# A change to a kernel

A Trainium2 kernel in raw Bass. Each change is traced through the code before it is run; then its result is given, and at the end why.

## The inputs

From the reference program:

~~~python
kernel_name = 'mk_vit_tower_d2_tok_img512_r4_47bc6d'
~~~

The reference program's inputs, by name, type and shape:

~~~text
x: float32 [128, 3, 176, 208]
L0_tok_W: float32 [128, 768]
L0_tok_b: float32 [128]
L0_tok_cls_token: float32 [1, 1, 128]
L0_tok_pos_emb: float32 [1, 144, 1]
L0_attn_ln_w: float32 [128]
L0_attn_ln_b: float32 [128]
L0_attn_in_proj_w: float32 [768, 128]
L0_attn_in_proj_b: float32 [768]
L0_attn_conv_w: float32 [256, 1, 4]
L0_attn_conv_b: float32 [256]
L0_attn_delta_w: float32 [256, 128]
L0_attn_delta_b: float32 [256]
L0_attn_state_mix: float32 [256]
L0_attn_skip_scale: float32 [256]
L0_attn_out_proj_w: float32 [128, 256]
L0_attn_out_proj_b: float32 [128]
L0_ffn_mr_w: float32 [3, 128, 128]
L0_ffn_mr_b: float32 [3, 128]
L0_ffn_mv_w: float32 [3, 128, 128]
L0_ffn_mv_b: float32 [3, 128]
L0_ffn_mv_alpha: float32 [3]
L0_ffn_gate_w: float32 [128, 8]
L0_ffn_gate_b: float32 [8]
L0_ffn_e_w1: float32 [8, 128, 512]
L0_ffn_e_b1: float32 [8, 512]
L0_ffn_e_w2: float32 [8, 512, 128]
L0_ffn_e_b2: float32 [8, 128]
L0_ffn_ln1_g: float32 [128]
L0_ffn_ln1_b: float32 [128]
L0_ffn_ln2_g: float32 [128]
L0_ffn_ln2_b: float32 [128]
L0_ffn_ln3_g: float32 [128]
L0_ffn_ln3_b: float32 [128]
L1_attn_w_qkv: float32 [128, 384]
L1_attn_b_qkv: float32 [384]
L1_attn_w_out: float32 [128, 128]
L1_attn_b_out: float32 [128]
L1_ffn_Wg: float32 [128, 16]
L1_ffn_bg: float32 [16]
L1_ffn_We: float32 [16, 128, 128]
L1_ffn_be: float32 [16, 128]
~~~

## The kernel

This version passes the check below. Parts that the changes do not touch are left out, as marked.

~~~python
from contextlib import ExitStack
import numpy as np
import concourse.bass as bass
from concourse import mybir
F32 = mybir.dt.float32
I32 = mybir.dt.int32
BF16 = mybir.dt.bfloat16
ALU = mybir.AluOpType
ACT = mybir.ActivationFunctionType
AX_X = mybir.AxisListType.X
D = 128
PATCH = 16
CHANNELS = 3
KC = CHANNELS * PATCH * PATCH // 128
GW, GH = 176 // PATCH, 208 // PATCH
NPATCH = GW * GH
S = NPATCH + 1
IMGS = 4
T = IMGS * S
T2 = T // 2
G = 96
NG = T // G
E = 8
# ... lines 24 to 32 left out
KW = 96
KPAD = 224
NWIN = (NQB + 1) // 2
# ... lines 36 to 98 left out
    return where, np.concatenate([np.asarray(v, np.float32) for v in parts.values()], axis=1)
def build(nc, images, a):
    tokens, REGION, NB = sizes(images)
    ITERS = images // (2 * IMGS)
# ... lines 103 to 106 left out
    with ExitStack() as ctx:
        def sem(name):
            return ctx.enter_context(nc.semaphore(name))
        def sems(name):
            return [sem(f"{name}{s}") for s in range(2)]
        def sb(name, shape, dt=F32, where=ctx):
            return where.enter_context(nc.sbuf_tensor(name, shape, dt))
# ... lines 114 to 117 left out
        P = [[ctx.enter_context(nc.psum_tensor(f"psum{s}{k}", [128, 2, 512], F32)) for k in range(2)]
             for s in range(2)]
        def pv(s, k):
            return P[s][k][:, :, 0:T2]
        def two(ap):
            return ap.rearrange("p (g n) -> p g n", g=2)
        def four(ap):
            return ap.rearrange("p (m n) -> p m n", m=IMGS)
# ... lines 126 to 133 left out
        def C(name):
            o, n = cw[name]
            return cst[:, o:o + n]
        def R(name):
            o, n = rw[name]
            return crow[:, o:o + n]
        def V(name, k=0):
            o, n = COLS[name]
            return col[:, o + k:o + k + 1]
# ... lines 143 to 145 left out
        slots = sb("slots", [G, ITERS * 4 * NG])
        weights = sb("weights", [G, ITERS * 4 * NG])
        out_rows = sb("out_rows", [G, ITERS * 4 * NG])
        chosen = sb("chosen", [G, E])
# ... lines 150 to 152 left out
        prep = sem("prep")
        prep_act = sem("prep_act")
        prep_pe = sem("prep_pe")
        consts_ready = sem("consts_ready")
# ... lines 157 to 162 stand in the diff
        def ln_pe(pe, s, src, k):
            for g in range(2):
                last = nc.tensor.matmul(P[s][1][:, g, 0:T2], C("center"), two(src)[:, g, :], start=True, stop=True)
            last.then_inc(centered[s], 1)
# ... lines 167 to 171 left out
        def ln_act_square(act, s, sq, k):
            act.wait_ge(centered[s], k + 1)
            nc.scalar.activation(two(sq), pv(s, 1), ACT.Square).then_inc(squared[s], 1)
        def ln_act_rstd(act, s, r, k, kr):
            act.wait_ge(variance[s], k + 1)
            nc.scalar.activation(two(r), pv(s, 0), ACT.Ln, bias=eps_col[:, 0:1]).then_inc(logvar[s], 1)
            act.wait_ge(logvar[s], kr + 1)
            nc.scalar.activation(r, r, ACT.Exp, scale=-0.5).then_inc(rstd[s], 1)
# ... lines 180 to 183 left out
        w_out = sb("w_out", [128, 2, D], F32, mem_a)
# ... lines 185 to 189 left out
        taps = sb("taps", [128, 8], F32, mem_a)
        conv_b = sb("conv_b", [128, 2], F32, mem_a)
        decay = sb("decay", [128, 2], F32, mem_a)
# ... lines 193 to 198 left out
        xin = pair("xin", [128, KC, IMGS * NPATCH])
        h0, sq, ra, rb = pair("h0", [128, T]), pair("sq", [128, T]), pair("ra", [128, T]), pair("rb", [128, T])
        xn1, xn2, res = pair("xn1", [128, T]), pair("xn2", [128, T]), pair("res", [128, T])
        unit = [[sb(f"unit{s}{u}", [128, T], F32, mem_a) for u in range(8)] for s in range(2)]
        zproj = [[sb(f"zproj{s}{c}", [128, T], F32, mem_a) for c in range(2)] for s in range(2)]
        pj = [[sb(f"pj{s}{c}", [128, IMGS, S + 3], F32, mem_a) for c in range(2)] for s in range(2)]
        acc = [[sb(f"acc{s}{c}", [128, T], F32, mem_a) for c in range(2)] for s in range(2)]
        h1, x2 = pair("h1", [128, T]), pair("x2", [128, T])
        pool2, pool4 = pair("pool2", [128, T // 2]), pair("pool4", [128, T // 4])
        rows = pair("rows", [G, NG, D])
        logit, lmask, cand = pair("logit", [G, NG, E]), pair("lmask", [G, NG, E]), pair("cand", [G, NG, E])
        pick1, pick2, picks = pair("pick1", [G, NG, E]), pair("pick2", [G, NG, E]), pair("picks", [G, NG, E])
        top1, top2, best = pair("top1", [G, NG]), pair("top2", [G, NG]), pair("best", [G, NG])
        wexp, wsum = pair("wexp", [G, NG]), pair("wsum", [G, NG])
# ... lines 213 to 223 stand in the diff
        mv_done, gelu_done = sems("mv_done"), sems("gelu_done")
        x2_stored, logits_done = sems("x2_stored"), sems("logits_done")
        turned, rows_ready, route_step = sems("turned"), sems("rows_ready"), sems("route_step")
        wexp_done, rank_done, slots_ready, scattered = (sems("wexp_done"), sems("rank_done"), sems("slots_ready"),
                                                        sems("scattered"))
# ... lines 229 to 240 stand in the diff
                src = a[src]
# ... lines 242 to 258 stand in the diff
        NLOADS = 10
        def a_prep_vector(v):
            n = [0]
            def step(ins):
                n[0] += 1
                ins.then_inc(prep, 1)
# ... lines 265 to 283 left out
                step(v.tensor_scalar(conv_b[:, c:c + 1], V("conv_b", c), V("skip", c), 2.0, ALU.mult, ALU.mult))
# ... lines 285 to 313 left out
        def a_prep_scalar(act):
            act.wait_ge(loaded, 16 * NLOADS)
            o, _ = COLS["state_mix"]
            nc.scalar.activation(decay[:], col[:, o:o + 2], ACT.Tanh, scale=0.5).then_inc(prep_act, 1)
            act.wait_ge(consts_ready, 1)
            nc.scalar.activation(alpha[:], alpha[:], ACT.Exp).then_inc(prep_act, 1)
        def a_prep_tensor(pe):
            pe.wait_ge(loaded, 16 * NLOADS)
            for u in range(8):
                last = nc.tensor.matmul(P[0][0][:, 0, u:u + 1], w_in[:, u, :], V("ln_b"), start=True, stop=True)
            last.then_inc(prep_pe, 1)
# ... lines 325 to 368 stand in the diff
                    for g in range(2):
                        dst = P[s][0][:, g, 0:T2]
                        nc.tensor.matmul(dst, w_mr[:, 0, :], two(x0[s][:])[:, g, :], start=True, stop=False)
                        nc.tensor.matmul(dst, w_mr[:, 1, :], two(pool2[s][:])[:, g, :].unsqueeze(2)
                                         .to_broadcast([128, T2 // 2, 2]), start=False, stop=False)
# ... lines 374 to 396 left out
                for s in range(2):
                    pe.wait_ge(ffn_step[s], FFN * i + 11)
                    for g in range(NG):
                        last = nc.tensor.matmul(P[s][0][0:G, 0, g * E:(g + 1) * E], x2[s][:, g * G:(g + 1) * G],
                                                w_gate[:], start=True, stop=True)
                    last.then_inc(logits_done[s], 1)
                    for g in range(NG):
# ... lines 404 to 428 stand in the diff
                    nc.scalar.activation(two(rb[s][:]), pv(s, 0), ACT.Ln, bias=eps_col[:, 1:2], scale=1.0 + EPS
                                         ).then_inc(logvar[s], 1)
                    act.wait_ge(logvar[s], RSA * i + 1)
# ... lines 432 to 437 stand in the diff
                        half = u not in DRIVE
                        ins = nc.scalar.activation(two(unit[s][u][:]), pv(s, u % 2), ACT.Tanh,
# ... lines 440 to 446 stand in the diff
                for n in (1, 2):
                    for s in range(2):
# ... lines 449 to 454 stand in the diff
                        nc.scalar.activation(two(view[s][k][:]), pv(s, k % 2), ACT.Gelu_apprx_tanh,
                                             bias=V("mv_b", k)).then_inc(gelu_done[s], 1)
                act.preload_act_table_set("natural_log_exp_and_others")
                for s in range(2):
                    ln_act_square(act, s, sq[s][:], LNA * i + 3)
                for s in range(2):
# ... lines 461 to 526 stand in the diff
                    v.tensor_tensor(two(x0[s][:]), pv(s, 1), two(ra[s][:]), ALU.mult).then_inc(ffn_step[s], 1)
                for s in range(2):
                    v.wait_ge(ffn_step[s], FFN * i + 1)
# ... lines 530 to 535 left out
                for s in range(2):
                    v.wait_ge(mr_done[s], i + 1)
                    v.scalar_tensor_tensor(out=two(pre[s][:]), in0=pv(s, 0), scalar=mr_bias[:, 0:1],
                                           in1=two(x0[s][:]), op0=ALU.add, op1=ALU.add).then_inc(ffn_step[s], 1)
# ... lines 540 to 543 left out
                for s in range(2):
                    v.wait_ge(ffn_step[s], FFN * i + 5)
                    v.tensor_scalar(x1[s][:], x1[s][:], V("ln1_b"), None, ALU.add).then_inc(ffn_step[s], 1)
                for k in range(3):
                    for s in range(2):
                        v.wait_ge(gelu_done[s], 3 * i + k + 1)
                        if k:
                            v.wait_ge(ffn_step[s], FFN * i + 6 + k)
                        v.scalar_tensor_tensor(out=pre[s][:], in0=view[s][k][:], scalar=alpha[:, k:k + 1],
                                               in1=(pre if k else x1)[s][:], op0=ALU.mult, op1=ALU.add
# ... lines 554 to 567 stand in the diff
            done = [[0, 0]]
            def both(make):
                n = done[0][0]
                for s in range(2):
                    if n:
                        v.wait_ge(route_step[s], ROUTE * i + n)
                    make(s).then_inc(route_step[s], 1)
                done[0][0] += 1
            for s in range(2):
                v.wait_ge(logits_done[s], i + 1)
                v.tensor_tensor(logit[s][:], P[s][0][0:G, 0, 0:NG * E].rearrange("p (g e) -> p g e", e=E),
                                RR("gate_b")[0:G, :].unsqueeze(1).to_broadcast([G, NG, E]), ALU.add
                                ).then_inc(route_step[s], 1)
            done[0][0] = 1
            for top, pick, src in ((top1, pick1, logit), (top2, pick2, lmask)):
# ... lines 583 to 586 left out
                both(lambda s: v.tensor_tensor(pick[s][:], cand[s][:], over_e(best[s][:]), ALU.is_equal))
                if top is top1:
                    both(lambda s: v.scalar_tensor_tensor(out=lmask[s][:], in0=pick1[s][:], scalar=-3e38,
                                                          in1=logit[s][:], op0=ALU.mult, op1=ALU.add))
# ... lines 591 to 596 stand in the diff
            def at(tile, s, choice):
                return tile[:, bass.DynSlice(i * 4 * NG + s * 2 * NG + choice * NG, NG)]
# ... lines 599 to 638 stand in the diff
                    for choice in range(2):
                        for g in range(NG):
                            n = choice * NG + g
                            pool.indirect_dma_start(
# ... lines 643 to 648 stand in the diff
        mem_b = ExitStack()
        WCOLS = FF + FC * D + FC + 1
        w_blk = pair("w_blk", [128, WCOLS], F32, mem_b)
# ... lines 652 to 665 left out
        w_landed, r_landed, block_stored = sems("w_landed"), sems("r_landed"), sems("block_stored")
        in_turned, xt_ready, hid_done, hid_ready = (sems("in_turned"), sems("xt_ready"), sems("hid_done"),
                                                    sems("hid_ready"))
        y_done, yt_ready, out_turned, rows_out_ready = (sems("y_done"), sems("yt_ready"), sems("out_turned"),
                                                        sems("rows_out_ready"))
# ... lines 671 to 673 left out
        def b_sync(sp):
            sp.wait_ge(table_ready, 1)
            for s in range(2):
                sp.wait_ge(scattered[s], 16 * 2 * NG * ITERS)
# ... lines 678 to 686 left out
            def load(n, s, k, first):
                if not first:
                    hold(sp, yt_ready[s], k)
                e = sp.value_load(table[0:1, bass.DynSlice(NB + n, 1)], min_val=0, max_val=E - 1)
                sp.dma_start(w_blk[s][:], a["w_exp"][bass.DynSlice(e * 128, 128), :]).then_inc(w_landed[s], 16)
                r = sp.value_load(table[0:1, bass.DynSlice(n, 1)], min_val=0, max_val=E * REGION)
                sp.dma_start(rows_in[s][:].rearrange("p c d -> p (c d)"),
                             expert_in[bass.DynSlice(r, BLK), :].rearrange("(p c) d -> p (c d)", c=CB)
                             ).then_inc(r_landed[s], 16)
# ... lines 696 to 709 left out
        def b_tensor(pe):
            pe.wait_ge(chosen_new, 2 * ITERS)
            for s in range(2):
                pe.wait_ge(rows_ready[s], 2 * ITERS)
                pe.wait_ge(slots_ready[s], ITERS)
            nc.tensor.matmul(YB[0][:, 0:E], C("ones")[0:G, :], chosen[:], start=True, stop=True).then_inc(count_done, 1)
# ... lines 716 to 773 left out
        def b_vector(v):
            n = [0]
            def chain(ins):
                n[0] += 1
                ins.then_inc(table_step, 1)
# ... lines 779 to 802 left out
            chain(v.tensor_tensor(shift[:], shift[:], R("first"), ALU.subtract))
# ... lines 804 to 867 left out
        h_landed, choice_step, gathered = sems("h_landed"), sems("choice_step"), sems("gathered")
        moe_done, trunk_step = sems("moe_done"), sems("trunk_step")
        qk_done, qk_ready = sems("qk_done"), sems("qk_ready")
        val_done, val_ready, qdiag_ready = sems("val_done"), sems("val_ready"), sems("qdiag_ready")
        scores_done, min_ready, ex_ready = sems("scores_done"), sems("min_ready"), sems("ex_ready")
        soft_step = sems("soft_step")
        ext_done, ext_ready, pv_done, own_ready = sems("ext_done"), sems("ext_ready"), sems("pv_done"), sems("own_ready")
        att_ready, proj_done = sems("att_ready"), sems("proj_done")
        bias_done = sem("bias_done")
        tail_step, router_pe, pick_step, pick_exp = (sems("tail_step"), sem("router_pe"), sem("pick_step"),
                                                     sem("pick_exp"))
        gate_ready, wsel_landed = sem("gate_ready"), sems("wsel_landed")
        last_done, out_step, out_stored = sems("last_done"), sems("out_step"), sems("out_stored")
# ... lines 881 to 887 left out
        PICK = 9
        ITEMS = [(u, s) for u in range(NU) for s in range(2)]
        def item(j):
# ... lines 891 to 898 stand in the diff
            tail(0)
            trunk(1)
            if ITERS > 2:
                with eng.Fori(1, ITERS - 1) as i:
# ... lines 903 to 907 left out
        def c_sync(sp):
            for dst, src in ((w_qkv, "w_qkv"), (w_att, "w_att"), (w_g, "w_g")):
                sp.dma_start(dst[:], a[src]).then_inc(loaded_c, 16)
            def load(n):
                for s in range(2):
                    sp.dma_start(h1c[s][:], h1_dram[:, a_range(n, s)]).then_inc(h_landed[s], 16)
                    sp.dma_start(x2c[s][:], x2_dram[:, a_range(n, s)]).then_inc(h_landed[s], 16)
# ... lines 915 to 938 left out
            for s in range(2):
                sp.wait_ge(out_stored[s], 16 * ITERS)
        def c_pool(pool):
            for s in range(2):
                pool.wait_ge(block_stored[s], 16 * (NB // 2))
            def gather(n, s, k):
                pool.indirect_dma_start(
                    out=ycho[s][:, k, :], out_offset=None, in_=expert_out[:, :],
# ... lines 947 to 952 stand in the diff
                    if u >= 2:
                        pool.wait_ge(scores_done[s], NU * i + u - 1)
                    pool.tensor_tensor(
                        qdiag[s][u % 2][:],
                        qs[s][:, u * UB * QB:(u + 1) * UB * QB].rearrange("p (b q) -> p b q", b=UB).unsqueeze(2)
                        .to_broadcast([128, UB, HEADS, QB]),
# ... lines 959 to 971 stand in the diff
                    gather(0, s, k)
            c_steps(pool, lambda n: None, attention, lambda i: None)
        def c_tensor(pe):
# ... lines 975 to 977 left out
            nc.tensor.matmul(P[1][1][:, 1, 0:1], w_att[:], V("v_b"), start=True, stop=True).then_inc(bias_done, 1)
            def moe(n, fresh):
                for s in range(2):
                    pe.wait_ge(gathered[s], 16 * 2 * NG * (n + 1))
                    pe.wait_ge(choice_step[s], 2 * n + 2)
                    if not fresh:
                        pe.wait_ge(logvar[s], RS0 + LNC * n)
                    for g in range(NG):
                        dst = P[s][0][:, g // 3, (g % 3) * G:(g % 3 + 1) * G]
# ... lines 987 to 990 left out
                    last.then_inc(moe_done[s], 1)
# ... lines 992 to 1032 left out
            def last_layer(q):
                pe.wait_ge(pick_step, PICK * (q + 1))
                nc.tensor.matmul(P[1][1][:, 0, 0:NI], C("ones")[0:NI, :], gdiag[:], start=True, stop=True
                                 ).then_inc(router_pe, 1)
                for s in range(2):
                    pe.wait_ge(wsel_landed[s], 16 * IMGS * (q + 1))
# ... lines 1039 to 1044 left out
            def attention(i, last, more):
                def scores(u, s):
                    pe.wait_ge(qdiag_ready[s], NU * i + u + 1)
                    if u == 1 and last:
                        pe.wait_ge(out_step[s], (IMGS + 1) * (i - 1) + IMGS)
# ... lines 1050 to 1052 left out
                    for b in range(UB):
                        n = u * UB + b
                        m, qb = n // NQB, n % NQB
                        done = nc.tensor.matmul(bank[:, b * KW:(b + 1) * KW],
# ... lines 1057 to 1059 left out
                    done.then_inc(scores_done[s], 1)
                def turn(u, s):
                    pe.wait_ge(soft_step[s], SOFT * (NU * i + u + 1))
                    for b in range(UB):
                        done = nc.tensor.transpose(P[s][0][0:KW, 1, b * 128:(b + 1) * 128], ex[s][u % 2][:, b, :],
                                                   C("ident"))
                    done.then_inc(ext_done[s], 1)
                def values(u, s):
# ... lines 1068 to 1071 left out
                    while b < UB:
# ... lines 1073 to 1075 left out
                        done = nc.tensor.matmul(P[s][1][:, 0, b * 128:(b + c) * 128], val[s][:, m * NWIN + j, :],
# ... lines 1077 to 1079 left out
                    done.then_inc(pv_done[s], 1)
# ... lines 1081 to 1094 left out
                for s in range(2):
                    pe.wait_ge(att_ready[s], NU * (i + 1))
                    for g in range(2):
                        done = nc.tensor.matmul(P[s][0][:, g, 0:T2], w_att[:], two(att[s][:])[:, g, :],
                                                start=True, stop=True)
                    done.then_inc(proj_done[s], 1)
# ... lines 1101 to 1113 left out
            for s in range(2):
                pe.wait_ge(tail_step[s], TAIL * ITERS)
            nc.tensor.matmul(P[0][0][0:NI, 0, 0:E2], means[:], w_g[:], start=True, stop=True).then_inc(router_pe, 1)
            last_layer(ITERS - 1)
        def c_scalar(act):
# ... lines 1119 to 1140 left out
            def attention(i, last, more):
                def exps(u, s):
                    act.wait_ge(min_ready[s], NU * i + u + 1)
                    for b in range(UB):
                        done = nc.scalar.activation(ex[s][u % 2][:, b, :], score_bank(u, s)[:, b * KW:(b + 1) * KW],
# ... lines 1146 to 1158 left out
            def pick(i):
# ... lines 1160 to 1171 left out
        def c_vector(v):
# ... lines 1173 to 1212 left out
            def gates(q):
                v.wait_ge(router_pe, 2 * q + 2)
                v.tensor_copy(gate_bc[:], P[1][1][:, 0, 0:NI]).then_inc(gate_ready, 1)
# ... lines 1216 to 1222 left out
            def residual(q, s):
                v.wait_ge(out_step[s], (IMGS + 1) * q + IMGS)
# ... lines 1225 to 1271 left out
            def tail(i):
# ... lines 1273 to 1276 left out
                for s in range(2):
                    v.wait_ge(rstd[s], RS0 + LNC * i + 3)
                    v.tensor_tensor(two(xm[s][:]), pv(s, 1), two(rc[s][:]), ALU.mult).then_inc(tail_step[s], 1)
# ... lines 1280 to 1301 left out
        def c_pick(v, i):
            done = [0]
            def step(ins):
                ins.then_inc(pick_step, 1)
                done[0] += 1
            def settle():
                v.wait_ge(pick_step, PICK * i + done[0])
# ... lines 1309 to 1354 left out
def kernel(**inputs):
# ... lines 1356 to 1360 left out
    def chunks(w, n):
        return w.reshape(n, 128)
    x = f["x"].reshape(steps, IMGS, CHANNELS, GW, PATCH, GH, PATCH).transpose(0, 2, 4, 6, 1, 3, 5)
    x = x.reshape(steps, KC, 128, IMGS * NPATCH).transpose(0, 2, 1, 3)
# ... lines 1365 to 1372 stand in the diff
        "conv_b": f["L0_attn_conv_b"].reshape(2, 128).T, "state_mix": f["L0_attn_state_mix"].reshape(2, 128).T,
        "skip": f["L0_attn_skip_scale"].reshape(2, 128).T, "out_b": f["L0_attn_out_proj_b"], "tok_b": f["L0_tok_b"],
        "cls": f["L0_tok_cls_token"], "mr_b": f["L0_ffn_mr_b"].T, "ln1_g": f["L0_ffn_ln1_g"],
        "ln1_b": f["L0_ffn_ln1_b"], "mv_b": f["L0_ffn_mv_b"].T, "ln2_g": f["L0_ffn_ln2_g"],
# ... lines 1377 to 1408 left out
~~~

## The check

Each version is built for the chip and then run in the instruction-level simulator with its race detector on. The run must end, and the outputs must be finite and agree with the reference within bounds. A version can fail by a data race, a semaphore race, a deadlock, NaN or inf, wrong values, a read of memory that it has not written, or a refusal by the build. The simulator fills memory that was never written with NaN and refuses most reads of bytes that still belong to an earlier tile. The race detector takes semaphore waits and drains, with what follows from them, as order. Queue order serves between TensorE's matmuls and transposes, except in the row-tile case below; on another engine it does not order a compute instruction's write after an earlier compute instruction's read, whatever the distance. It also counts as data races, when nothing orders them, two engines on one PSUM bank and 32-partition quadrant, reads included; two matmuls from different row tiles of one tiling mode into one bank and quadrant; and two Pool instructions in which different Q7 cores both read or both write the same 16 partitions, the cores being counted from each operand's start partition. A wait on an engine's compute instruction covers its earlier compute instructions. Most reads of SBUF or PSUM bytes last written under another tensor's name are refused, padding included.

## Change 1, to the kernel above

~~~diff
--- before.py
+++ after.py
@@ -157,6 +157,8 @@
         centered, squared, variance = sems("centered"), sems("squared"), sems("variance")
         logvar, rstd, normed = sems("logvar"), sems("rstd"), sems("normed")
         held = {"sync": sem("held_sync"), "pool": sem("held_pool")}
+        def first(n):
+            return isinstance(n, int) and n == 0
         def hold(eng, s, value):
             eng.wait_ge(s, value)
             eng.sem_inc(held["pool" if eng is nc.gpsimd else "sync"], 1)
@@ -213,11 +215,11 @@
         newly = pair("newly", [G, E])
         slot = pair("slot", [G, 2 * NG])
         slot_i = pair("slot_i", [G, 2 * NG], I32)
-        DELTA, DRIVE, PROJ, GATE = (0, 1), (2, 3), (4, 5), (6, 7)
+        PROJ, DELTA, DRIVE, GATE = (0, 3), (1, 4), (2, 5), (6, 7)
         x_landed, tok_done, embedded = sems("x_landed"), sems("tok_done"), sems("embedded")
         res_done = sems("res_done")
         unit_done, unit_act = sems("unit_done"), sems("unit_act")
-        delta_step = sems("delta_step")
+        delta_ready, drive_ready = sems("delta_ready"), sems("drive_ready")
         mix_step = sems("mix_step")
         out_done, h1_ready, h1_stored = sems("out_done"), sems("h1_ready"), sems("h1_stored")
         ffn_step, mr_done = sems("ffn_step"), sems("mr_done")
@@ -229,12 +231,18 @@
         chosen_new = sem("chosen_new")
         LNA = 4
         RSA = LNA + 1
-        MIX = 11
+        CONV, STATES = 5, IMGS + 2
+        MIX = 2 * (CONV + STATES)
         FFN = 11
         x0, x1, view = xn1, xn2, [[unit[s][u] for u in (0, 1, 2)] for s in range(2)]
         pre = rb
         def a_range(i, s):
             return bass.DynSlice((2 * i + s) * T, T)
+        def a_steps(eng, step):
+            step(0, True)
+            with eng.Fori(1, ITERS - 1) as i:
+                step(i, True)
+            step(ITERS - 1, False)
         def a_sync(sp):
             for dst, src in ((cst, "cst"), (crow, "crow"), (col, "col"), (row, "row"), (w_tok, "w_tok"),
                              (w_in, "w_in"), (w_out, "w_out"), (w_mr, "w_mr"), (w_mv, "w_mv"), (w_gate, "w_gate")):
@@ -242,17 +250,23 @@
                 if src.shape[0] == 1:
                     src = src.to_broadcast([128, src.shape[1]])
                 sp.dma_start(dst[:], src).then_inc(loaded, 16)
-            with sp.Fori(0, ITERS) as i:
-                for s in range(2):
-                    hold(sp, tok_done[s], i)
-                    sp.dma_start(xin[s][:], a["x"][bass.DynSlice(2 * i + s, 1)].rearrange("o p k n -> (o p) k n")
+            def load(n):
+                for s in range(2):
+                    if not first(n):
+                        hold(sp, tok_done[s], 2 * n)
+                    sp.dma_start(xin[s][:], a["x"][bass.DynSlice(2 * n + s, 1)].rearrange("o p k n -> (o p) k n")
                                  ).then_inc(x_landed[s], 16)
+            def step(i, more):
+                if more:
+                    load(i + 1)
                 for s in range(2):
                     hold(sp, h1_ready[s], i + 1)
                     sp.dma_start(h1_dram[:, a_range(i, s)], h1[s][:]).then_inc(h1_stored[s], 16)
                 for s in range(2):
                     hold(sp, ffn_step[s], FFN * i + 11)
                     sp.dma_start(x2_dram[:, a_range(i, s)], x2[s][:]).then_inc(x2_stored[s], 16)
+            load(0)
+            a_steps(sp, step)
             for s in range(2):
                 sp.wait_ge(h1_stored[s], 16 * ITERS)
                 sp.wait_ge(x2_stored[s], 16 * ITERS)
@@ -325,44 +339,70 @@
         def a_tensor(pe):
             a_prep_tensor(pe)
             pe.wait_ge(consts_ready, 2)
-            with pe.Fori(0, ITERS) as i:
-                for s in range(2):
-                    pe.wait_ge(x_landed[s], 16 * i + 16)
-                    pe.wait_ge(slots_ready[s], i)
+            def embed(n):
+                for s in range(2):
+                    pe.wait_ge(x_landed[s], 16 * n + 16)
+                    if not first(n):
+                        pe.wait_ge(unit_act[s], 8 * n - 1)
                     for g in range(2):
                         for k in range(KC):
                             last = nc.tensor.matmul(P[s][0][:, g, 0:2 * NPATCH], w_tok[:, k, :],
                                                     xin[s][:, k, g * 2 * NPATCH:(g + 1) * 2 * NPATCH],
                                                     start=(k == 0), stop=(k == KC - 1))
-                    last.then_inc(tok_done[s], 1)
+                        last.then_inc(tok_done[s], 1)
+            def ranks(i):
+                for s in range(2):
+                    pe.wait_ge(route_step[s], ROUTE * i + 13)
+                    if s or not first(i):
+                        pe.wait_ge(chosen_new, 2 * i + s)
+                    dst = P[s][1][0:G, 1, 0:NG * E].rearrange("p (g e) -> p g e", e=E)
+                    nc.tensor.matmul(dst, C("before")[0:G, :], picks[s][:], start=True, stop=False)
+                    for g in range(NG - 1):
+                        nc.tensor.matmul(dst[:, g + 1:NG, :], C("ones")[0:G, 0:G],
+                                         picks[s][:, g:g + 1, :].to_broadcast([G, NG - 1 - g, E]),
+                                         start=False, stop=False)
+                    nc.tensor.matmul(dst, C("ones")[0:G, 0:G], chosen[:].unsqueeze(1).to_broadcast([G, NG, E]),
+                                     start=False, stop=True).then_inc(rank_done[s], 1)
+            def step(i, more):
                 for s in range(2):
                     pe.wait_ge(embedded[s], 2 * i + 2)
-                    pe.wait_ge(rows_ready[s], 2 * i)
+                    if not first(i):
+                        pe.wait_ge(rows_ready[s], 2 * i)
                     ln_pe(pe, s, h0[s][:], LNA * i)
                 for s in range(2):
+                    if not first(i):
+                        pe.wait_ge(route_step[s], ROUTE * (i - 1) + 1)
                     ln_pe_var(pe, s, sq[s][:], LNA * i)
                 for u in range(8):
+                    if u == 1 and not first(i):
+                        ranks(i - 1)
                     for s in range(2):
                         if u == 0:
                             pe.wait_ge(normed[s], 2 * i + 2)
+                        if u == 1 and not first(i):
+                            pe.wait_ge(route_step[s], ROUTE * (i - 1) + 16)
                         if u >= 2:
                             pe.wait_ge(unit_act[s], 8 * i + u - 1)
                         for g in range(2):
                             last = nc.tensor.matmul(P[s][u % 2][:, g, 0:T2], w_in[:, u, :], two(xn2[s][:])[:, g, :],
                                                     start=True, stop=True)
                         last.then_inc(unit_done[s], 1)
-                for s in range(2):
-                    pe.wait_ge(mix_step[s], 2 * MIX * (i + 1))
+                if more:
+                    embed(i + 1)
+                for s in range(2):
+                    pe.wait_ge(mix_step[s], MIX * (i + 1))
                     pe.wait_ge(unit_act[s], 8 * i + 8)
                     for g in range(2):
                         for c in range(2):
-                            last = nc.tensor.matmul(P[s][0][:, g, 0:T2], w_out[:, c, :], two(acc[s][c][:])[:, g, :],
+                            last = nc.tensor.matmul(P[s][1][:, g, 0:T2], w_out[:, c, :], two(acc[s][c][:])[:, g, :],
                                                     start=(c == 0), stop=(c == 1))
                     last.then_inc(out_done[s], 1)
                 for s in range(2):
                     pe.wait_ge(h1_ready[s], i + 1)
                     ln_pe(pe, s, h1[s][:], LNA * i + 1)
                 for s in range(2):
+                    if more:
+                        pe.wait_ge(embedded[s], 2 * i + 4)
                     ln_pe_var(pe, s, sq[s][:], LNA * i + 1)
                 for s in range(2):
                     pe.wait_ge(ffn_step[s], FFN * i + 3)
@@ -404,25 +444,23 @@
                         last = nc.tensor.transpose(P[s][1][0:G, g // 4, (g % 4) * 128:(g % 4 + 1) * 128],
                                                    x2[s][:, g * G:(g + 1) * G], C("ident"))
                     last.then_inc(turned[s], 1)
-                for s in range(2):
-                    pe.wait_ge(route_step[s], ROUTE * i + 13)
-                    pe.wait_ge(chosen_new, 2 * i + s)
-                    dst = P[s][0][0:G, 1, 0:NG * E].rearrange("p (g e) -> p g e", e=E)
-                    nc.tensor.matmul(dst, C("before")[0:G, :], picks[s][:], start=True, stop=False)
-                    for g in range(NG - 1):
-                        nc.tensor.matmul(dst[:, g + 1:NG, :], C("ones")[0:G, 0:G],
-                                         picks[s][:, g:g + 1, :].to_broadcast([G, NG - 1 - g, E]),
-                                         start=False, stop=False)
-                    nc.tensor.matmul(dst, C("ones")[0:G, 0:G], chosen[:].unsqueeze(1).to_broadcast([G, NG, E]),
-                                     start=False, stop=True).then_inc(rank_done[s], 1)
+            embed(0)
+            a_steps(pe, step)
+            ranks(ITERS - 1)
         ROUTE = 25
         def a_scalar(act):
             a_prep_scalar(act)
             act.wait_ge(consts_ready, 2)
             act.preload_act_table_set("natural_log_exp_and_others")
-            with act.Fori(0, ITERS) as i:
+            def second_weight(i):
+                for s in range(2):
+                    act.wait_ge(route_step[s], ROUTE * i + 14)
+                    nc.scalar.activation(wexp[s][:], wexp[s][:], ACT.Exp).then_inc(wexp_done[s], 1)
+            def step(i, more):
                 for s in range(2):
                     ln_act_square(act, s, sq[s][:], LNA * i)
+                if not first(i):
+                    second_weight(i - 1)
                 for s in range(2):
                     act.wait_ge(variance[s], LNA * i + 1)
                     nc.scalar.activation(two(ra[s][:]), pv(s, 0), ACT.Ln, bias=eps_col[:, 0:1]).then_inc(logvar[s], 1)
@@ -432,6 +470,7 @@
                     nc.scalar.activation(ra[s][:], ra[s][:], ACT.Exp, scale=-0.5).then_inc(rstd[s], 1)
                     act.wait_ge(logvar[s], RSA * i + 2)
                     nc.scalar.activation(rb[s][:], rb[s][:], ACT.Exp, scale=-0.5).then_inc(rstd[s], 1)
+                act.preload_act_table_set("gelu_apprx_tanh_and_others")
                 for u in range(8):
                     for s in range(2):
                         act.wait_ge(unit_done[s], 8 * i + u + 1)
@@ -440,7 +479,7 @@
                                                    bias=(in_half if half else in_bias)[:, u:u + 1],
                                                    scale=0.5 if half else 1.0)
                         if u in PROJ:
-                            ins = nc.scalar.activation(two(zproj[s][u - PROJ[0]][:]), pv(s, u % 2), ACT.Identity,
+                            ins = nc.scalar.activation(two(zproj[s][PROJ.index(u)][:]), pv(s, u % 2), ACT.Identity,
                                                        bias=in_bias[:, u:u + 1])
                         ins.then_inc(unit_act[s], 1)
                 act.preload_act_table_set("natural_log_exp_and_others")
@@ -449,6 +488,7 @@
                         ln_act_square(act, s, sq[s][:], LNA * i + n)
                     for s in range(2):
                         ln_act_rstd(act, s, ra[s][:], LNA * i + n, RSA * i + n + 1)
+                act.preload_act_table_set("gelu_apprx_tanh_and_others")
                 for k in range(3):
                     for s in range(2):
                         act.wait_ge(mv_done[s], 3 * i + k + 1)
@@ -461,66 +501,85 @@
                     ln_act_rstd(act, s, ra[s][:], LNA * i + 3, RSA * i + 4)
                 for s in range(2):
                     act.wait_ge(turned[s], i + 1)
-                    act.wait_ge(scattered[s], 16 * 2 * NG * i)
+                    if not first(i):
+                        act.wait_ge(scattered[s], 16 * 2 * NG * i)
                     for b, (g0, g1) in enumerate(((0, 4), (4, NG))):
                         nc.scalar.activation(rows[s][:, g0:g1, :].rearrange("p g d -> p (g d)"),
                                              P[s][1][0:G, b, 0:(g1 - g0) * 128], ACT.Copy).then_inc(rows_ready[s], 1)
-                for s in range(2):
-                    act.wait_ge(route_step[s], ROUTE * i + 14)
-                    nc.scalar.activation(wexp[s][:], wexp[s][:], ACT.Exp).then_inc(wexp_done[s], 1)
+            a_steps(act, step)
+            second_weight(ITERS - 1)
         def a_vector(v):
             a_prep_vector(v)
-            with v.Fori(0, ITERS) as i:
-                for s in range(2):
-                    v.wait_ge(tok_done[s], i + 1)
+            def embedding(n):
+                for s in range(2):
+                    if not first(n):
+                        v.wait_ge(res_done[s], n)
                     for g in range(2):
+                        v.wait_ge(tok_done[s], 2 * n + g + 1)
                         v.tensor_tensor(four(h0[s][:])[:, 2 * g:2 * g + 2, 1:S],
                                         P[s][0][:, g, 0:2 * NPATCH].rearrange("p (m n) -> p m n", m=2),
                                         posb[:, 1:S].unsqueeze(1).to_broadcast([128, 2, NPATCH]),
                                         ALU.add).then_inc(embedded[s], 1)
+            def conv(i, c):
+                k = MIX * i + CONV * c
+                for s in range(2):
+                    v.wait_ge(unit_act[s], 8 * i + PROJ[c] + 1)
+                    v.scalar_tensor_tensor(out=pj[s][c][:, :, 3:], in0=four(unit[s][PROJ[c]][:]), scalar=1.0,
+                                           in1=four(zproj[s][c][:]), op0=ALU.add, op1=ALU.mult
+                                           ).then_inc(mix_step[s], 1)
+                for s in range(2):
+                    v.wait_ge(mix_step[s], k + 1)
+                    v.tensor_scalar(four(acc[s][c][:]), pj[s][c][:, :, 3:], taps[:, 4 * c + 3:4 * c + 4],
+                                    conv_b[:, c:c + 1], ALU.mult, ALU.add).then_inc(mix_step[s], 1)
+                for s in range(2):
+                    v.wait_ge(unit_act[s], 8 * i + DELTA[c] + 1)
+                    v.tensor_scalar(unit[s][DELTA[c]][:], unit[s][DELTA[c]][:], 1.0, 2e-4, ALU.add, ALU.max
+                                    ).then_inc(delta_ready[s], 1)
+                for n, tap in enumerate((2, 1, 0)):
+                    for s in range(2):
+                        v.wait_ge(mix_step[s], k + 2 + n)
+                        v.scalar_tensor_tensor(out=four(acc[s][c][:]), in0=pj[s][c][:, :, tap:tap + S],
+                                               scalar=taps[:, 4 * c + tap:4 * c + tap + 1],
+                                               in1=four(acc[s][c][:]), op0=ALU.mult, op1=ALU.add
+                                               ).then_inc(mix_step[s], 1)
+            def states(i, c):
+                k = MIX * i + 2 * CONV + STATES * c
+                for s in range(2):
+                    v.wait_ge(drive_ready[s], 2 * i + c + 1)
+                    for m in range(IMGS):
+                        v.tensor_tensor_scan(four(unit[s][DRIVE[c]][:])[:, m, :],
+                                             decay[:, c:c + 1].to_broadcast([128, S]),
+                                             four(unit[s][DELTA[c]][:])[:, m, :], 0.0, ALU.mult, ALU.add
+                                             ).then_inc(mix_step[s], 1)
+                for s in range(2):
+                    v.wait_ge(mix_step[s], k + IMGS)
+                    v.tensor_tensor(acc[s][c][:], acc[s][c][:], unit[s][DRIVE[c]][:], ALU.add
+                                    ).then_inc(mix_step[s], 1)
+                for s in range(2):
+                    v.wait_ge(mix_step[s], k + IMGS + 1)
+                    v.wait_ge(unit_act[s], 8 * i + GATE[c] + 1)
+                    v.scalar_tensor_tensor(out=acc[s][c][:], in0=unit[s][GATE[c]][:], scalar=1.0,
+                                           in1=acc[s][c][:], op0=ALU.add, op1=ALU.mult).then_inc(mix_step[s], 1)
+            def step(i, more):
                 for s in range(2):
                     v.wait_ge(rstd[s], RSA * i + 1)
                     v.tensor_tensor(two(xn1[s][:]), pv(s, 1), two(ra[s][:]), ALU.mult).then_inc(normed[s], 1)
                     v.wait_ge(rstd[s], RSA * i + 2)
                     v.tensor_tensor(two(xn2[s][:]), pv(s, 1), two(rb[s][:]), ALU.mult).then_inc(normed[s], 1)
-                for c in range(2):
-                    for s in range(2):
-                        v.wait_ge(unit_act[s], 8 * i + PROJ[c] + 1)
-                        v.scalar_tensor_tensor(out=pj[s][c][:, :, 3:], in0=four(unit[s][PROJ[c]][:]), scalar=1.0,
-                                               in1=four(zproj[s][c][:]), op0=ALU.add, op1=ALU.mult
-                                               ).then_inc(mix_step[s], 1)
-                    for s in range(2):
-                        v.wait_ge(mix_step[s], MIX * (2 * i + c) + 1)
-                        v.tensor_scalar(four(acc[s][c][:]), pj[s][c][:, :, 3:], taps[:, 4 * c + 3:4 * c + 4],
-                                        conv_b[:, c:c + 1], ALU.mult, ALU.add).then_inc(mix_step[s], 1)
-                    for n, tap in enumerate((2, 1, 0)):
-                        for s in range(2):
-                            v.wait_ge(mix_step[s], MIX * (2 * i + c) + 2 + n)
-                            v.scalar_tensor_tensor(out=four(acc[s][c][:]), in0=pj[s][c][:, :, tap:tap + S],
-                                                   scalar=taps[:, 4 * c + tap:4 * c + tap + 1],
-                                                   in1=four(acc[s][c][:]), op0=ALU.mult, op1=ALU.add
-                                                   ).then_inc(mix_step[s], 1)
-                    for s in range(2):
-                        v.wait_ge(delta_step[s], 4 * i + 2 * c + 2)
-                        for m in range(IMGS):
-                            v.tensor_tensor_scan(four(unit[s][DRIVE[c]][:])[:, m, :],
-                                                 decay[:, c:c + 1].to_broadcast([128, S]),
-                                                 four(unit[s][DELTA[c]][:])[:, m, :], 0.0, ALU.mult, ALU.add
-                                                 ).then_inc(mix_step[s], 1)
-                    for s in range(2):
-                        v.wait_ge(mix_step[s], MIX * (2 * i + c) + 5 + IMGS)
-                        v.tensor_tensor(acc[s][c][:], acc[s][c][:], unit[s][DRIVE[c]][:], ALU.add
-                                        ).then_inc(mix_step[s], 1)
-                    for s in range(2):
-                        v.wait_ge(mix_step[s], MIX * (2 * i + c) + 6 + IMGS)
-                        v.wait_ge(unit_act[s], 8 * i + GATE[c] + 1)
-                        v.scalar_tensor_tensor(out=acc[s][c][:], in0=unit[s][GATE[c]][:], scalar=1.0,
-                                               in1=acc[s][c][:], op0=ALU.add, op1=ALU.mult).then_inc(mix_step[s], 1)
+                if not first(i):
+                    a_route_rows(v, i - 1)
+                conv(i, 0)
+                conv(i, 1)
+                states(i, 0)
+                if more:
+                    embedding(i + 1)
+                states(i, 1)
                 for s in range(2):
                     v.wait_ge(out_done[s], i + 1)
                     v.wait_ge(res_done[s], i + 1)
-                    v.wait_ge(h1_stored[s], 16 * i)
-                    v.scalar_tensor_tensor(out=two(h1[s][:]), in0=pv(s, 0), scalar=V("out_b"), in1=two(res[s][:]),
+                    if not first(i):
+                        v.wait_ge(h1_stored[s], 16 * i)
+                    v.scalar_tensor_tensor(out=two(h1[s][:]), in0=pv(s, 1), scalar=V("out_b"), in1=two(res[s][:]),
                                            op0=ALU.add, op1=ALU.add).then_inc(h1_ready[s], 1)
                 for s in range(2):
                     v.wait_ge(rstd[s], RSA * i + 3)
@@ -554,14 +613,18 @@
                                                ).then_inc(ffn_step[s], 1)
                 for s in range(2):
                     v.wait_ge(rstd[s], RSA * i + 5)
-                    v.wait_ge(x2_stored[s], 16 * i)
+                    if not first(i):
+                        v.wait_ge(x2_stored[s], 16 * i)
                     v.scalar_tensor_tensor(out=two(x2[s][:]), in0=pv(s, 1), scalar=V("ln2_g"), in1=two(ra[s][:]),
                                            op0=ALU.mult, op1=ALU.mult).then_inc(ffn_step[s], 1)
                 for s in range(2):
                     v.wait_ge(ffn_step[s], FFN * i + 10)
                     v.tensor_scalar(x2[s][:], x2[s][:], V("ln2_b"), None, ALU.add).then_inc(ffn_step[s], 1)
-                a_route(v, i)
-        def a_route(v, i):
+                a_route_top(v, i)
+            embedding(0)
+            a_steps(v, step)
+            a_route_rows(v, ITERS - 1)
+        def a_route_top(v, i):
             def over_e(ap):
                 return ap.unsqueeze(2).to_broadcast([G, NG, E])
             rev = R("rev")[0:G, :].unsqueeze(1).to_broadcast([G, NG, E])
@@ -591,6 +654,32 @@
             both(lambda s: v.tensor_tensor(picks[s][:], pick1[s][:], pick2[s][:], ALU.add))
             both(lambda s: v.tensor_tensor(wexp[s][:], top2[s][:], top1[s][:], ALU.subtract))
             both(lambda s: v.tensor_reduce(newly[s][:], picks[s][:].rearrange("p g e -> p e g"), AX_X, ALU.add))
+            assert done[0][0] == 15
+        def a_route_rows(v, i):
+            done = [15]
+            def both(make):
+                for s in range(2):
+                    v.wait_ge(route_step[s], ROUTE * i + done[0])
+                    make(s).then_inc(route_step[s], 1)
+                done[0] += 1
+            for s in range(2):
+                v.wait_ge(rank_done[s], i + 1)
+                if s or not first(i):
+                    v.wait_ge(chosen_new, 2 * i + s)
+                v.tensor_tensor(chosen[:], chosen[:], newly[s][:], ALU.add).then_inc(chosen_new, 1)
+                v.tensor_tensor(cand[s][:], P[s][1][0:G, 1, 0:NG * E].rearrange("p (g e) -> p g e", e=E),
+                                R("first")[0:G, :].unsqueeze(1).to_broadcast([G, NG, E]), ALU.add
+                                ).then_inc(route_step[s], 1)
+            done[0] = 16
+            for choice, pick in ((0, pick1), (1, pick2)):
+                both(lambda s: v.tensor_tensor(logit[s][:], cand[s][:], pick[s][:], ALU.mult))
+                both(lambda s: v.tensor_reduce(slot[s][:, choice * NG:(choice + 1) * NG], logit[s][:], AX_X,
+                                               ALU.add))
+            both(lambda s: v.tensor_copy(slots[:, bass.DynSlice(i * 4 * NG + s * 2 * NG, 2 * NG)], slot[s][:]))
+            for s in range(2):
+                if not first(i):
+                    v.wait_ge(scattered[s], 16 * 2 * NG * i)
+                v.tensor_copy(slot_i[s][:], slot[s][:]).then_inc(slots_ready[s], 1)
             for s in range(2):
                 v.wait_ge(wexp_done[s], i + 1)
             both(lambda s: v.tensor_scalar(wsum[s][:], wexp[s][:], 1.0, None, ALU.add))
@@ -599,40 +688,9 @@
             both(lambda s: v.reciprocal(wsum[s][:], wsum[s][:]))
             both(lambda s: v.tensor_copy(at(weights, s, 0), wsum[s][:]))
             both(lambda s: v.tensor_tensor(at(weights, s, 1), wexp[s][:], wsum[s][:], ALU.mult))
-            for s in range(2):
-                v.wait_ge(rank_done[s], i + 1)
-                v.wait_ge(chosen_new, 2 * i + s)
-                v.wait_ge(route_step[s], ROUTE * i + 19)
-                v.tensor_tensor(chosen[:], chosen[:], newly[s][:], ALU.add).then_inc(chosen_new, 1)
-                v.tensor_tensor(cand[s][:], P[s][0][0:G, 1, 0:NG * E].rearrange("p (g e) -> p g e", e=E),
-                                R("first")[0:G, :].unsqueeze(1).to_broadcast([G, NG, E]), ALU.add
-                                ).then_inc(route_step[s], 1)
-            done[0][0] = 20
-            for choice, pick in ((0, pick1), (1, pick2)):
-                both(lambda s: v.tensor_tensor(logit[s][:], cand[s][:], pick[s][:], ALU.mult))
-                both(lambda s: v.tensor_reduce(slot[s][:, choice * NG:(choice + 1) * NG], logit[s][:], AX_X,
-                                               ALU.add))
-            both(lambda s: v.tensor_copy(slots[:, bass.DynSlice(i * 4 * NG + s * 2 * NG, 2 * NG)], slot[s][:]))
-            assert done[0][0] == ROUTE
-            for s in range(2):
-                v.wait_ge(scattered[s], 16 * 2 * NG * i)
-                v.tensor_copy(slot_i[s][:], slot[s][:]).then_inc(slots_ready[s], 1)
+            assert done[0] == ROUTE
         def a_pool(pool):
-            with pool.Fori(0, ITERS) as i:
-                for s in range(2):
-                    pool.wait_ge(embedded[s], 2 * i + 2)
-                    pool.wait_ge(normed[s], 2 * i + 1)
-                    pool.tensor_tensor(res[s][:], h0[s][:], xn1[s][:], ALU.add).then_inc(res_done[s], 1)
-                for c in range(2):
-                    for s in range(2):
-                        hold(pool, unit_act[s], 8 * i + DELTA[c] + 1)
-                        pool.tensor_scalar(unit[s][DELTA[c]][:], unit[s][DELTA[c]][:], 1.0, 2e-4, ALU.add, ALU.max
-                                           ).then_inc(delta_step[s], 1)
-                    for s in range(2):
-                        pool.wait_ge(unit_act[s], 8 * i + DRIVE[c] + 1)
-                        pool.wait_ge(delta_step[s], 4 * i + 2 * c + 1)
-                        pool.tensor_tensor(unit[s][DELTA[c]][:], unit[s][DELTA[c]][:], unit[s][DRIVE[c]][:], ALU.mult
-                                           ).then_inc(delta_step[s], 1)
+            def scatter(i):
                 for s in range(2):
                     hold(pool, rows_ready[s], 2 * i + 2)
                     hold(pool, slots_ready[s], i + 1)
@@ -643,6 +701,21 @@
                                 out=expert_in[:, :],
                                 out_offset=bass.IndirectOffsetOnAxis(ap=slot_i[s][:, n:n + 1], axis=0),
                                 in_=rows[s][:, g, :], in_offset=None).then_inc(scattered[s], 16)
+            def step(i, more):
+                for s in range(2):
+                    pool.wait_ge(embedded[s], 2 * i + 2)
+                    pool.wait_ge(normed[s], 2 * i + 1)
+                    pool.tensor_tensor(res[s][:], h0[s][:], xn1[s][:], ALU.add).then_inc(res_done[s], 1)
+                for c in range(2):
+                    for s in range(2):
+                        pool.wait_ge(delta_ready[s], 2 * i + c + 1)
+                        pool.wait_ge(unit_act[s], 8 * i + DRIVE[c] + 1)
+                        pool.tensor_tensor(unit[s][DELTA[c]][:], unit[s][DELTA[c]][:], unit[s][DRIVE[c]][:], ALU.mult
+                                           ).then_inc(drive_ready[s], 1)
+                if not first(i):
+                    scatter(i - 1)
+            a_steps(pool, step)
+            scatter(ITERS - 1)
             for s in range(2):
                 pool.wait_ge(scattered[s], 16 * 2 * NG * ITERS)
         mem_a.close()
@@ -891,8 +964,6 @@
             return ITEMS[j] if 0 <= j < len(ITEMS) else None
         def score_bank(u, s):
             return (P[s][0][:, 0, 0:UB * KW], P[s][1][:, 1, 0:UB * KW])[u % 2]
-        def first(n):
-            return isinstance(n, int) and n == 0
         def c_steps(eng, trunk, attention, tail):
             trunk(0)
             attention(0, last=False, more=True)
@@ -947,6 +1018,12 @@
                     in_offset=bass.IndirectOffsetOnAxis(ap=place[s][:, k:k + 1], axis=0)).then_inc(gathered[s], 16)
             def attention(i, last, more):
                 todo = [(s, k) for s in range(2) for k in range(2 * NG)] if more else []
+                def fetch(which):
+                    for s, k in which:
+                        if k == 0:
+                            hold(pool, choice_step[s], 2 * i + 3)
+                            hold(pool, moe_done[s], i + 1)
+                        gather(i + 1, s, k)
                 for u, s in ITEMS:
                     if u == 0:
                         pool.wait_ge(qk_ready[s], 2 * i + 1)
@@ -959,13 +1036,9 @@
                         C("head_rows").unsqueeze(1).unsqueeze(3).to_broadcast([128, UB, HEADS, QB]),
                         ALU.mult).then_inc(qdiag_ready[s], 1)
                     if u >= 3:
-                        for s2, k in todo[:2]:
-                            if k == 0:
-                                hold(pool, choice_step[s2], 2 * i + 3)
-                                hold(pool, moe_done[s2], i + 1)
-                            gather(i + 1, s2, k)
-                        todo = todo[2:]
-                assert not todo
+                        fetch(todo[:1])
+                        todo = todo[1:]
+                fetch(todo)
             for s in range(2):
                 pool.wait_ge(choice_step[s], 1)
                 for k in range(2 * NG):
@@ -1365,8 +1438,8 @@
     w_tok = f["L0_tok_W"].reshape(D, PATCH, PATCH, CHANNELS).transpose(3, 1, 2, 0).reshape(KC, 128, D).transpose(1, 0, 2)
     in_w, in_b = f["L0_attn_in_proj_w"].reshape(6, 128, D), f["L0_attn_in_proj_b"].reshape(6, 128)
     de_w, de_b = f["L0_attn_delta_w"].reshape(2, 128, D), f["L0_attn_delta_b"].reshape(2, 128)
-    order_w = np.stack([de_w[0], de_w[1], in_w[4], in_w[5], in_w[0], in_w[1], in_w[2], in_w[3]])
-    order_b = np.stack([de_b[0], de_b[1], in_b[4], in_b[5], in_b[0], in_b[1], in_b[2], in_b[3]])
+    order_w = np.stack([in_w[0], de_w[0], in_w[4], in_w[1], de_w[1], in_w[5], in_w[2], in_w[3]])
+    order_b = np.stack([in_b[0], de_b[0], in_b[4], in_b[1], de_b[1], in_b[5], in_b[2], in_b[3]])
     conv_w = f["L0_attn_conv_w"].reshape(2, 128, 4).transpose(1, 0, 2).reshape(128, 8)
     parts = {
         "ln_w": f["L0_attn_ln_w"], "ln_b": f["L0_attn_ln_b"], "in_b": order_b.T, "conv_w": conv_w,
~~~

### Trace

1. Diff, in order.
- `first(n)` moves up. Unit order becomes `PROJ=(0,3)`, `DELTA=(1,4)`, `DRIVE=(2,5)`, `GATE=(6,7)`. `delta_step` becomes `delta_ready` and `drive_ready`. `MIX` becomes 22.
- `a_steps` peels the first and last steps. SP prefetches `xin` for n = i+1.
- PE: `embed(i+1)` writes P[s][0] after the unit matmuls. `ranks(i-1)` runs before u == 1 and writes P[s][1] bank 1 (formerly P[s][0] bank 1). The output projection moves to P[s][1]. `ranks(ITERS-1)` follows the last step.
- ACT: `second_weight(i-1)` moves into the next step, and gelu table preloads are added.
- Vector: `embedding`, `conv`, `states`, `a_route_top` and `a_route_rows` are split out, with the rows part one step late.
- Pool: the delta clamp goes to Vector, and the scatter runs one step late. Phase C gathers are paced one at a time.
- Host: `order_w` and `order_b` are re-stacked.

2. Sizes: S = 11*13+1 = 144, T = 576, T2 = 288, G = 96, NG = 6. Each P[s][k] spans two banks of 512 fp32.

3. `xin` prefetch. `tok_done` now rises 2 per embed. `load(n)` waits for 2n, meaning embeds 0 to n-1 are finished, and PE waits `x_landed` 16n+16. With n = 0, 1 and the last n the counts agree.

4. Does `embed(i+1)` overwrite live data in P[s][0]? Unit 6 is its last tenant, and `unit_act >= 8n-1` = 8i+7 is ACT's finish of u = 6. `ln_pe_var` for LNA*i+1 reuses P[s][0] and waits `embedded` 2i+4. In the last step nothing was embedded, and `unit_act` 8i+8 covers it. Safe. For `h0`, `res_done >= n` covers Pool's read, and the `rstd` waits cover PE's.

5. Mixer counts. `conv` gives 1+1+3 = 5 increments. `states` gives 4+1+1 = 6. The total is 22 = MIX, and `states` uses k = 22i+10+6c. Pool's product waits `delta_ready` 2i+c+1 and `unit_act`, and the scan waits `drive_ready` 2i+c+1. They match.

6. The stack order is proj0, delta0, drive0, proj1, delta1, drive1, gate0, gate1, which agrees with the tuples. `PROJ.index(u)` gives 0 and 1. The bias preparation that might depend on the order is partly left out.

7. Route counts. The top part ends at 15, with `picks` 13th, `wexp` 14th, `newly` 15th. The rows part gives `cand` 16, four steps to 20, `slots` 21, `wsum` 22, reciprocal 23, weights 24 and 25 = ROUTE. PE waits +13 and +16, ACT waits +14. All correct.

8. Does deferral deadlock? In step i, PE issues u = 0, then `ranks(i-1)` needs +13, already made at the end of Vector's step i-1. Vector's rows part needs `rank_done` i and `wexp_done` i. ACT makes the latter after its squares, before the `rstd` that Vector already awaited. Pool's `scatter(i-1)` needs `slots_ready` i, which Vector makes before `conv`. ACT's rows copy needs 16*12*i scattered, supplied by that scatter. No cycle.

9. `ranks(i-1)` in a middle step, such as i = 5. P[s][1] bank 1 held the transposes of step 4. `pe.wait_ge(rows_ready[s], 2 * i)` = 10 before `ln_pe` shows ACT read them. The centred h0 placed there next is read by Vector, covered by `normed` 2i+2 at u = 0. Then u = 1 waits `route_step` 25*4+16 before writing. The middle trips are clean in that bank.

10. The last trip: `ranks(ITERS-1)` directly after `step(ITERS-1, False)`. The step's last PE work is the transpose into `P[s][1][0:G, g // 4, ...]`. For g = 4 and 5 that is bank 1, columns 0 to 255. ACT reads it with `P[s][1][0:G, b, 0:(g1 - g0) * 128]`, b = 1, and then increments `rows_ready`. Now `ranks` writes `P[s][1][0:G, 1, 0:NG * E]`, bank 1, columns 0 to 47, partitions 0 to 95. Which wait separates ACT's read from this write?
 - `pe.wait_ge(route_step[s], ROUTE * i + 13)`: Vector's top part waits `logits_done` and its own `route_step`, and nothing from ACT's rows copy.
 - `pe.wait_ge(chosen_new, 2 * i + s)`: for s = 0 this comes from the previous step's rows part. For s = 1 it is Vector's add after `rank_done[0]`, again without ACT.
 - `rows_ready` 2i is waited at the start of the step, and it covers only the previous step's copies. The value 2*ITERS is not awaited by PE until `b_tensor`.
 So the PE write is unordered against ACT's read of the same bank, quadrants and bytes. In the old code the ranks went to P[s][0] bank 1, which ACT does not read at that point. The Trainium skill's PSUM page names a TensorE write with a ScalarE read of one bank and quadrant as a collision. The overwritten transposes can also give wrong `rows`.

11. Could timing hide it? The detector counts order from waits, so a slow Vector chain of 13 steps does not supply one. ACT also waits `scattered` there, which can delay its copy.

12. A second place: `v.tensor_tensor(chosen[:], chosen[:], newly[s][:], ...)` lost the `route_step` +19 wait. In middle steps the `normed` wait on PE before `ranks` covers the `newly` writes. In the last call PE waits only +13 for s = 0, while `newly[0]` is +15. Only the `route_step[1]` +14 wait ahead of `newly[1]`, `rank_done[0]` and `chosen_new` 2i stand between, and none of them covers `newly[0]`, so Vector's read after its own write has no covering wait. The Vector page of the Trainium skill states that its drain does not make this safe. For s = 1, `chosen_new` 2i+1 comes from an instruction behind `newly[1]`, so that one is closed.

13. Remaining places. `slot_i` waits for the previous scatter and `slot` is covered by `route_step` +20. Phase C's `fetch` keeps both holds at k == 0 before any gather of that s, and the remainder is issued at the end. All gathers stay counted.

14. Weighing: the steady loop holds, and deadlock and count faults are excluded. The peeled tail has at least two unordered pairs, present on every schedule. `newly[0]` on Vector and PSUM P[s][1] bank 1 between PE and ACT are both data races, so whichever is met first, the class is the same. The forecast is a data race in the last step.

Verdict before the run: it fails with a data race (chance of passing: 4 in 100).

### Result

The version failed with a data race.

~~~text
PsumBankConflict: PSUM bank conflict (core 0): PE WRITE(psum01) and the earlier Activation READ(psum01) both use PSUM bank 3, partitions 0-31, and nothing orders them: the earlier instruction is Activation instruction #958 and engine PE is only synchronized with Activation instructions through #956.
Prior Instruction I-2063 : ACT Activation out=[dt.float32@rows0_set+512:[[768, 96], [1, 256]]] in=[dt.float32@psum01_set+512:[[1024, 96], [1, 256]], 0, 1, 0] func=ActivationFunctionType.Copy  update:S[rows_ready0]++1
Current Instruction I-5518 :  PE Matmult wait:S[chosen_new]>=30 out=[dt.float32@psum01_set+512:[[1024, 96], [1, 48]]] in=[dt.float32@picks0_set:[[48, 96], [1, 48]], dt.float32@cst_set+384:[[1912, 96], [1, 96]]] start_tensor_calc=True stop_tensor_calc=False tile_size=(128, 128) tile_position=(0, 0) 
~~~

## Trying a fix

Step 10 names this fault. `chosen_new>=30` is 2*15+0, so the write is s = 0 of `ranks(ITERS-1)`. ACT #958 is the b = 1 copy from psum01 into rows0+512; PE knows only #956. A per-s `rows_ready` wait of 2*i+2 inside `ranks` covers every call. Step 12's `newly` needs +15.

~~~diff
--- before.py
+++ after.py
@@ -353,4 +353,5 @@
             def ranks(i):
                 for s in range(2):
+                    pe.wait_ge(rows_ready[s], 2 * i + 2)
                     pe.wait_ge(route_step[s], ROUTE * i + 13)
                     if s or not first(i):
@@ -667,4 +668,5 @@
                 if s or not first(i):
                     v.wait_ge(chosen_new, 2 * i + s)
+                v.wait_ge(route_step[s], ROUTE * i + 15)
                 v.tensor_tensor(chosen[:], chosen[:], newly[s][:], ALU.add).then_inc(chosen_new, 1)
                 v.tensor_tensor(cand[s][:], P[s][1][0:G, 1, 0:NG * E].rearrange("p (g e) -> p g e", e=E),
~~~

Both ACT copies of one s end before PE writes its ranks. In the other calls the count equals the 2*i already awaited. The last copies need only the transposes and the scatter of step ITERS-2, so no cycle arises. Count 15 is reached before the rows part, and Vector itself makes 16 afterwards. The remaining risk is a fault in the left-out start of phase B, where Vector's weight steps now follow `slots_ready`. A pass is likely. Chance of passing: 83 in 100.

The patched version passed the check.

The run confirms that the two waits together pass; the patched version was not run on a chip. The `rows_ready` wait cures the reported fault by supplying the missing order. It gives up the overlap of the last ranks of each `s` with ACT's copies for that `s`, and Vector's last rows part, which waits `rank_done`, then follows those copies too; the deferral stays. The `route_step` wait closes step 12's pair, but no run tested it alone. The printed lines show no further place to mend.

## Why change 1 failed

The deciding rule, in the check and in the PSUM page of the Trainium skill, is that two engines on one bank and quadrant need an order, reads included. Before the change the ranks went to `P[s][0]` bank 1, which the copies do not read. The PSUM page says that such an overlap raises `PSUM_COLLISION` and corrupts reads. A chip is exposed whenever ACT's copy is late, for example held by its `scattered` wait; not run.

The trace in hindsight. The forecast was right, and step 10 decided it. Steps 5 and 7 hold on a recount: 5 + 6 per channel gives `MIX` 22, and the route counts end at 15 and 25. In step 4, 8i+7 is the finish of u = 6.

Step 12's second fault, `newly[0]` read behind `rank_done` and `chosen_new` 2i, which do not cover it, is not in the message. The patched version closes it with `v.wait_ge(route_step[s], ROUTE * i + 15)`, and the kernel before the change did so with its +19 wait. Whether it would be reported alone is not run. Step 6 left the bias preparation open because some of its lines are left out; the patched version's pass, which includes the values, speaks for it.

To carry over. When deferred work is peeled into an epilogue, check separately on that path the last reader of what it overwrites, in PSUM the last access of another engine to the bank and quadrant, and the last writer of what it reads, because a wait at the head of the next loop step does not run there.
